# A change to a kernel

A Trainium2 kernel in raw Bass. Each change is traced through the code before it is run; then its result is given, and at the end why.

## The inputs

The reference program's inputs, by name, type and shape:

~~~text
L0_attn_x: float32 [4, 1024, 256]
L0_attn_W_xproj: float32 [130, 256]
L0_attn_dt_bias: float32 [2]
L0_attn_A_log: float32 [2]
L0_attn_D: float32 [2]
L0_ffn_w1: float32 [256, 1024]
L0_ffn_b1: float32 [1024]
L0_ffn_w2: float32 [1024, 256]
L0_ffn_b2: float32 [256]
L1_attn_Wqkv: float32 [256, 768]
L1_attn_bqkv: float32 [768]
L1_attn_Wout: float32 [256, 256]
L1_attn_bout: float32 [256]
L1_attn_omega: float32 [2, 16, 16, 32]
L1_attn_quad_nodes: float32 [2]
L1_attn_quad_weights: float32 [2]
L1_ffn_router_w: float32 [8, 256]
L1_ffn_expert_bias: float32 [8]
L1_ffn_w1: float32 [8, 512, 256]
L1_ffn_w3: float32 [8, 512, 256]
L1_ffn_w2: float32 [8, 256, 512]
L1_ffn_sw1: float32 [2, 512, 256]
L1_ffn_sw3: float32 [2, 512, 256]
L1_ffn_sw2: float32 [2, 256, 512]
~~~

## The kernel

This version passes the check below. Parts that the changes do not touch are left out, as marked.

~~~python
from contextlib import ExitStack
import numpy as np
import concourse.bass as bass
from concourse import mybir
F32 = mybir.dt.float32
I32 = mybir.dt.int32
ALU = mybir.AluOpType
ACT = mybir.ActivationFunctionType
AX = mybir.AxisListType
P = 128
BATCH, SEQ, D = 4, 1024, 256
KD = D // P
CHUNK = 128
STEPS = SEQ // CHUNK
# ... lines 15 to 18 left out
FD = MF * RF
PAIRS = HEADS1 // 2
VP = 32
# ... lines 22 to 68 left out
def wait(eng, sem, value):
    if not isinstance(value, int) or value > 0:
        eng.wait_ge(sem, value)
def in_pairs(eng, pairs, body):
# ... lines 73 to 76 left out
    with eng.Fori(1, pairs - 1) as j:
# ... lines 78 to 83 left out
def is_turn(j, k, n):
    return isinstance(j, int) and 2 * j + k == n
TINY = 1e-37
def next_weights(early):
    e = early[:]
    at = 2 * KD * 3 * D
    wq = e[:, 0:at].rearrange("p (t k n) -> p t k n", t=2, k=KD)
    wo = e[:, at:at + 2 * KD * D].rearrange("p (t k n) -> p t k n", t=2, k=KD)
    om = e[:, at + 2 * KD * D:].rearrange("p (t k n) -> p t k n", t=2, k=PAIRS)
    return wq, wo, om
def phase_mixer(nc, x, xt, w, per_head, masks, w1, b1, w2, b2, later, ident, x2, xg, zeros_done, arow, drow,
# ... lines 95 to 100 left out
    with ExitStack() as ctx:
# ... lines 102 to 114 left out
        after = sb("after", [P, NB * P])
# ... lines 116 to 173 left out
        LAST = STEPS - 1
# ... lines 175 to 178 left out
        def is_(i, n):
            return isinstance(i, int) and i == n
# ... lines 181 to 184 left out
        def has_ssd(i):
            return not isinstance(i, int) or 0 <= i < STEPS
        def second(i):
            return isinstance(i, int) and i == 1
# ... lines 189 to 192 left out
        def wait(eng, name, value):
            if not isinstance(value, int) or value > 0:
# ... lines 195 to 198 left out
        def turns_after(eng, body):
            body(1, 1)
            with eng.Fori(1, STEPS // 2 - 1) as j:
# ... lines 202 to 207 left out
        def _(sp):
# ... lines 209 to 245 left out
            def body(i, k):
                more = has_ssd(i) and (not isinstance(i, int) or i + 2 < STEPS)
                if more:
# ... lines 249 to 255 left out
                    if isinstance(i, int) and i == 0:
# ... lines 257 to 259 left out
                    if isinstance(i, int) and i == 0:
# ... lines 261 to 280 left out
        def _(gp):
# ... lines 282 to 287 left out
            def body(i, k):
                if not isinstance(i, int) or 1 <= i < STEPS:
                    clear(2 * i - 2)
                if not isinstance(i, int) or 1 <= i < STEPS - 1:
                    clear(2 * i - 1)
                for m in range(MT):
                    if has_ffn(i):
                        n = MT * (i - 1) + m
                        gp.wait_ge(s["hhi_ready"], n + 1)
                        wait(gp, "h_used", n - 3)
                        gp.tensor_tensor(hhl[:, m % 4, 1], h[:, m % 4], hhl[:, m % 4, 0].bitcast(F32), ALU.subtract).then_inc(s["hlo_ready"], 1)
                    if m == 4 and has_ssd(i):
                        gp.wait_ge(s["x1_ready"], i + 1)
                        wait(gp, "z_ready", i - 1)
                        gp.tensor_tensor(xb[:, k], x1[:], b2s[:].unsqueeze(1).to_broadcast([P, BATCH, D]), ALU.add).then_inc(s["xb_ready"], 1)
# ... lines 303 to 305 left out
        def _(pe):
# ... lines 307 to 344 left out
            def turn(i, kd):
# ... lines 346 to 348 left out
                elif not isinstance(i, int) or i + 1 < STEPS:
# ... lines 350 to 377 left out
            def body(i, k):
                ahead = has_ssd(i) and (not isinstance(i, int) or i + 1 < STEPS)
                for m in range(MT):
# ... lines 381 to 384 left out
                    if m == 2 and ahead:
                        if not isinstance(i, int) or i > 0:
# ... lines 387 to 405 left out
                    if m == 4 and isinstance(i, int) and i == 0:
# ... lines 407 to 413 left out
            def step_sizes(part, lo, hi):
                for n in range(lo, hi):
                    pe.wait_ge(first_in[n], 16)
                    for b in range(BATCH):
                        for kd in range(KD):
                            at = (n * BATCH + b) * HEADS0
                            mm = pe.matmul(ps[:, H + part, at:at + HEADS0], first_rows(n)[:, kd, b * P:(b + 1) * P], wsb[:, kd, 0:HEADS0],
# ... lines 421 to 448 left out
        def _(act):
# ... lines 450 to 483 left out
            def body(i, k):
                ahead = has_ssd(i) and (not isinstance(i, int) or i + 1 < STEPS)
# ... lines 486 to 545 left out
        def _(ve):
# ... lines 547 to 698 left out
            def body(i, k):
                ahead = has_ssd(i) and (not isinstance(i, int) or i + 1 < STEPS)
# ... lines 701 to 752 left out
def phase_attention(nc, x2, bqkv, bout, masks, x3, routed_w, wlo, ids, rows_out, x2_stored, x3_stored, early, x0, x0_in, fc, halves):
    with ExitStack() as ctx:
# ... lines 755 to 759 left out
        bq = sb("bqkv", [P, 3 * D])
        bo = sb("bout", [P, D])
        tri = sb("tri", [P, P])
        xr = x0
        xb = sb("xb", [P, BATCH, D])
        xts = sb("xts", [P, 2, KD, TOK], F32R)
        qk = sb("qk", [P, BATCH, 2 * D])
        sq = sb("sq", [P, BATCH, 2 * D])
        va = sb("va", [P, BATCH, HEADS1, VP])
        nrm = sb("nrm", [P, 2, BATCH * 2 * HEADS1])
        qkt = sb("qkt", [P, 2, 2 * KD, TOK], F32R)
        cf = sb("cf", [P, 2, 2, TOK])
        qf = sb("qf", [P, 4, TOK])
        kf = sb("kf", [P, 4, TOK])
        kr = sb("kr", [P, 2, BATCH, P])
        sm = sb("sm", [P, 2, 2, BATCH, P])
        state = sb("state", [P, PAIRS, BATCH, VP])
        ot = sb("ot", [P, PAIRS, 2 * P])
        den = sb("den", [P, 2, 4 * BATCH])
        cr = sb("cr", [P, BATCH, HEADS1, HD])
        ctxt = sb("ctxt", [P, 2, KD, TOK], F32R)
        z = sb("z", [P, BATCH, D])
        out = rows_out
        stats = sb("stats", [P, BATCH, 6])
        small = sb("small", [P, 6, BATCH])
        eraw = sb("eraw", [P, 2, EC])
        ehi = sb("ehi", [P, EC], F32R)
        elo = sb("elo", [P, EC], F32R)
        eraw_in = [sem(f"eraw_in{k}") for k in range(2)]
        elo_out = sem("elo_out")
        ehi_ready = sem("ehi_ready")
        elo_ready = sem("elo_ready")
        ps = ctx.enter_context(nc.psum_tensor("c_ps", [P, 8, 512], F32))
        names = ("weights_in", "bias_in", "ln_done", "fc_ready", "x_in", "res_in",
                 "x_done", "x_hi", "x_free", "sq_ready", "rnorm_ready", "qn_ready", "feat_done", "clip_done", "exp_done",
                 "score_done", "mask_done", "kt_done", "kr_ready", "pair_done", "state_new", "ot_ready", "xb_ready",
                 "stats_ready", "out_ready", "stored", "norm_own", "ln_own", "bo_own", "pre_own",
                 "halves_set", "norm_ready", "var_ready", "root_own")
        s = {n: sem(n) for n in names if n != "stored"}
        s["stored"] = x3_stored
        block = ctx.enter_context(nc.Block())
        HIGH, LOW, KBIAS, QBIAS, AMP, LNA, NONE = (slice(n, n + 1) for n in range(7))
        FB, SC, KT, OB, X = 0, 2, 4, 5, 6
        SU = 2 * P
        LAST = STEPS - 1
# ... lines 805 to 820 stand in the diff
        def first(i):
            return isinstance(i, int) and i == -1
        def step_of(i, name, a):
            return i + 1 if (name, a) in LATER else i - 1 if (name, a) in EARLIER else i
        def x_list(i):
            return [(t, point, name, a) for t in range(PAIRS) for point, name, a in SLOTS_OF_X[t] if is_step(step_of(i, name, a))]
        def x_before(i, kinds):
            def count(j):
                return sum(name in kinds for _, _, name, _ in x_list(j))
            if isinstance(i, int):
                return sum(count(j) for j in range(-1, i))
            return count(2) * i + (x_before(1, kinds) - count(1))
        ALL = ("FT", "FQ", "FV", "FN", "BO", "BC", "BW")
        def x_events(i):
            n, h = x_before(i, ALL), x_before(i, HI)
            found = []
            for t, point, name, a in x_list(i):
                found.append((t, point, name, a, n, h))
                n = n + 1
                h = h + (name in HI)
            return found
# ... lines 842 to 849 stand in the diff
            n = PAIRS * i + (t - lag)
            if isinstance(n, int) and not 0 <= n < PAIRS_ALL:
                return None
            return n, (t - lag) % PAIRS
        def everything(eng, body):
            body(-1)
            body(0)
            with eng.Fori(1, LAST) as i:
                body(i)
            body(LAST)
            body(STEPS)
        def wait(eng, name, value):
            if not isinstance(value, int) or value > 0:
                eng.wait_ge(s[name], value)
        @block.sync
        def _(sp):
            prime(sp, [s[n] for n in ("out_ready", "stored")])
            sp.dma_start(bq[:], bqkv.partition_broadcast(P)).then_inc(s["bias_in"], 16)
            sp.dma_start(tri[:], masks[0]).then_inc(s["weights_in"], 16)
            sp.dma_start(bo[:], bout.partition_broadcast(P)).then_inc(s["weights_in"], 16)
            sp.dma_start(xb[:], x2[0]).then_inc(s["res_in"], 16)
            def body(i):
                if is_step(i + 2) and (not isinstance(i, int) or i + 2 < STEPS):
                    sp.wait_ge(s["x_done"], x_index(i, "FT", 1) + 1)
                    sp.dma_start(xr[:], x2[i + 2]).then_inc(s["x_in"], 16)
                if is_step(i - 1) and (not isinstance(i, int) or i < STEPS):
                    sp.wait_ge(s["x_free"], x_index(i, "BW", 1) + 1)
                    sp.dma_start(xb[:], x2[i]).then_inc(s["res_in"], 16)
                if is_step(i - 1):
                    sp.wait_ge(s["out_ready"], PRIMED + i)
                    sp.dma_start(x3[i - 1], out[:]).then_inc(s["stored"], 16)
            body(-1)
            body(0)
            sp.wait_ge(x2_stored, PRIMED + 16 * STEPS)
            with sp.Fori(1, LAST - 1) as i:
                body(i)
            body(LAST - 1)
            body(LAST)
            body(STEPS)
        ew = routed_w.rearrange("p e n -> p (e n)")
        EN = EXPERTS * WCOLS // EC
# ... lines 891 to 898 stand in the diff
                    if not (isinstance(i, int) and i == 1 and c == 0):
                        gp.wait_ge(elo_out, 16 * n)
                    gp.tensor_tensor(elo[:], eraw[:, k], ehi[:].bitcast(F32), ALU.subtract).then_inc(elo_ready, 1)
                    gp.wait_ge(elo_ready, PRIMED + n + 1)
                    gp.dma_start(wlo[:, bass.ds(n * EC, EC)], elo[:].bitcast(F32)).then_inc(elo_out, 16)
                    if not (isinstance(i, int) and i == LAST - 1 and c >= EPER - 2):
                        gp.dma_start(eraw[:, k], ew[:, bass.ds(n * EC + 2 * EC, EC)]).then_inc(eraw_in[k], 16)
            def body(i):
                if is_step(i - 1):
# ... lines 908 to 914 stand in the diff
                        gp.wait_ge(s["x_free"], x_index(i, "FQ", 2 * half + 1) + 1)
                        bb = slice(2 * half, 2 * half + 2)
                        gp.tensor_tensor(sq[:, bb], qk[:, bb], qk[:, bb], ALU.mult).then_inc(s["sq_ready"], 1)
                    gp.wait_ge(s["norm_ready"], f + 1)
                    gp.tensor_tensor(nrm[:, 1, :], nrm[:, 0, :], halves[:], ALU.pow).then_inc(s["rnorm_ready"], 1)
                    for c in range(KD):
                        gp.wait_ge(s["rnorm_ready"], f + 1)
                        heads = lambda ap: ap.rearrange("p b (s c h d) -> p (b s) c h d", s=2, c=KD, d=HD)[:, :, c]
# ... lines 923 to 928 stand in the diff
                gp.wait_ge(s["var_ready"], i)
                gp.tensor_tensor(small[:, 3, :], small[:, 2, :], halves[:, 0:BATCH], ALU.pow).then_inc(s["root_own"], 1)
                gp.wait_ge(s["root_own"], i)
                gp.tensor_tensor(small[:, 5, :], small[:, 0, :], small[:, 3, :], ALU.mult).then_inc(s["stats_ready"], 1)
            gp.memset(halves[:], -0.5).then_inc(s["halves_set"], 1)
            gp.wait_ge(s["halves_set"], 1)
            prime(gp, [elo_ready])
            for k in range(2):
                gp.dma_start(eraw[:, k], ew[:, k * EC:(k + 1) * EC]).then_inc(eraw_in[k], 16)
            body(-1)
            body(0)
            gp.wait_ge(s["weights_in"], WEIGHTS)
            body(1)
            with gp.Fori(2, LAST - 1) as i:
                body(i)
            body(LAST - 1)
            body(LAST)
            body(STEPS)
            gp.wait_ge(elo_out, 16 * EN)
        @block.tensor
        def _(pe):
            def split3(out_ap, lhs, rhs, kds):
                for kd in range(kds):
                    for q, (lp, rp) in enumerate(PARTS):
                        mm = pe.matmul(out_ap, lhs(lp, kd), rhs(rp, kd), start=kd == 0 and q == 0, stop=kd == kds - 1 and q == 2)
                return mm
            def x_step(i, name, a, n):
                step = step_of(i, name, a)
                xp = x_bank(i, name, a)
                before = {("FQ", 0): ("FT", 1), ("BC", 1): ("BO", 3), ("BW", 0): ("BC", 1)}.get((name, a))
                fresh = n - 1
                if before is not None:
                    order = [(m, b) for _, _, m, b, _, _ in x_events(i)]
                    if order.index((name, a)) - order.index(before) < 2:
                        fresh = n
                wait(pe, "x_free", fresh)
                if name == "FT":
                    if a == 0:
                        if first(i):
                            pe.wait_ge(x0_in, 16)
                        else:
                            pe.wait_ge(s["x_in"], 16 * step)
                    for b in range(BATCH):
                        mm = pe.transpose(ps[:, xp, b * P:(b + 1) * P], xr[:, b, a * P:(a + 1) * P], ids[:])
                elif name == "FQ":
# ... lines 974 to 979 left out
                elif name == "FN":
# ... lines 981 to 983 left out
                elif name == "BO":
# ... lines 985 to 998 left out
            def x_steps(i, t, point):
                for _, _, name, a, n, _ in x_at(i, t, point):
                    x_step(i, name, a, n)
            def features(i, t):
                n, _ = pair(i, t, 0)
                if t % 4 == 0:
                    k1 = (i - 1, 2) if t == 0 else (i, 3)
                    pe.wait_ge(s["x_free"], x_index(k1[0], "FN", k1[1]) + 1)
                wait(pe, "clip_done", n)
                rows = [slice(2 * HD * at, 2 * HD * (at + 1)) for at in (t % 4, (t + 1) % 4)]
# ... lines 1009 to 1027 left out
            def context(i, n, u):
# ... lines 1029 to 1039 left out
                for b in range(BATCH):
                    for h in range(2):
                        at, f = FD * (b % 2) + VP * h, slice(FD * h, FD * (h + 1))
                        pe.matmul(ps[at:at + VP, OB, (b // 2) * P:(b // 2 + 1) * P], state[f, u, b, :],
                                  qf[f, u % 4, b * P:(b + 1) * P], start=b < 2, stop=False, skip_group_check=True)
                for k in range(2):
                    for b in (2 * k, 2 * k + 1):
                        for h in range(2):
                            at = FD * (b % 2) + VP * h
                            mm = pe.matmul(ps[at:at + VP, OB, k * P:(k + 1) * P], va[:, b, 2 * u + h, :],
                                           sm[:, u % 2, h, b, :], start=False, stop=True, skip_group_check=True)
                mm.then_inc(s["pair_done"], 1)
            def body(i):
                for t in range(PAIRS):
                    if pair(i, t, 0) is not None:
                        features(i, t)
                    x_steps(i, t, A_)
                    if pair(i, t, 1) is not None:
                        scores(*pair(i, t, 1))
                        turn_keys(*pair(i, t, 1))
                    x_steps(i, t, B_)
                    if pair(i, t, 2) is not None:
                        context(i, *pair(i, t, 2))
                    x_steps(i, t, C_)
            everything(pe, body)
        @block.scalar
        def _(act):
            act.activation(fc[:, LNA], fc[:, QBIAS], ACT.Ln).then_inc(s["ln_done"], 1)
            def x_high(i, t, point):
                for _, _, name, a, n, h in x_at(i, t, point):
                    if name in HI:
                        act.wait_ge(s["x_done"], n + 1)
                        dst = {"FT": xts, "FN": qkt, "BC": ctxt}[name][:, 0, a, :]
                        act.activation(dst, ps[:, x_bank(i, name, a), :], ACT.Copy).then_inc(s["x_hi"], 1)
            def exponentials(n, u):
                act.wait_ge(s["clip_done"], n + 1)
                wait(act, "pair_done", n - 3)
                for q, (dst, bias) in enumerate(((qf, QBIAS), (kf, KBIAS))):
                    act.activation(dst[:, u % 4, :], cf[:, u % 2, q], ACT.Exp, bias=fc[:, bias]).then_inc(s["exp_done"], 1)
            def key_rows(n, u):
                act.wait_ge(s["kt_done"], n + 1)
                wait(act, "pair_done", n - 1)
                act.activation(kr[:, u % 2].rearrange("p b f -> p (b f)"), ps[:, KT, :], ACT.Copy).then_inc(s["kr_ready"], 1)
            def context_out(i, n, u):
                act.wait_ge(s["pair_done"], n + 1)
                act.activation(ot[:, u], ps[:, OB, 0:2 * P], ACT.Copy).then_inc(s["ot_ready"], 1)
            def expert_high(i, c):
                n = (i - 1) * EPER + c
                k = c % 2
                act.wait_ge(eraw_in[k], 16 * ((i - 1) * EPER // 2 + c // 2 + 1))
                act.wait_ge(elo_ready, PRIMED + n)
                act.activation(ehi[:], eraw[:, k], ACT.Copy).then_inc(ehi_ready, 1)
            def normalise(i):
                act.wait_ge(s["stats_ready"], i)
                act.wait_ge(x2_stored, PRIMED + 16 * STEPS)
                act.wait_ge(s["stored"], PRIMED + 16 * (i - 1))
                for b in range(BATCH):
                    last = act.activation(out[:, b, :], z[:, b, :], ACT.Identity, bias=small[:, 5, b:b + 1], scale=small[:, 3, b:b + 1])
                last.then_inc(s["out_ready"], 1)
            def body(i):
# ... lines 1100 to 1119 stand in the diff
            pre.mark(ve.memset(state[:], 0.0))
            pre.link(ve.memset(va[:], 0.0))
            pre.mark(ve.memset(va[:, :, :, HD:HD + 1], 1.0))
            ve.wait_ge(s["ln_done"], 1)
            pre.link(ve.tensor_tensor(fc[:, QBIAS], fc[:, LNA], fc[:, KBIAS], ALU.add))
            ve.tensor_tensor(fc[:, QBIAS], fc[:, QBIAS], fc[:, NONE], ALU.add).then_inc(s["fc_ready"], 1)
            def x_evac(i, t, point):
                for _, _, name, a, n, h in x_at(i, t, point):
                    step = step_of(i, name, a)
                    src = ps[:, x_bank(i, name, a), :]
                    if name in HI:
                        dst = {"FT": xts, "FN": qkt, "BC": ctxt}[name]
                        ve.wait_ge(s["x_hi"], h + 1)
                        ins = ve.tensor_tensor(dst[:, 1, a, :], src, dst[:, 0, a, :].bitcast(F32), ALU.subtract)
                    else:
                        ve.wait_ge(s["x_done"], n + 1)
                        if name == "FQ":
                            if first(i) and a == 0:
                                ve.wait_ge(s["bias_in"], 16)
                            if a == 0:
                                wait(ve, "qn_ready", 2 * step)
                            ins = ve.tensor_tensor(qk[:, a, :], src, bq[:, 0:2 * D], ALU.add)
                        elif name == "FV":
                            wait(ve, "pair_done", PAIRS * step)
                            v_bias = bq[:, 2 * D:].rearrange("p (h d) -> p h d", h=HEADS1).unsqueeze(1).to_broadcast([P, 2, HEADS1, HD])
                            ins = ve.tensor_tensor(va[:, 2 * a:2 * a + 2, :, 0:HD], src.rearrange("p (b h d) -> p b h d", b=2, h=HEADS1),
                                                   v_bias, ALU.add)
                        elif name == "BO":
                            ch = Chain(ve, s["bo_own"], 2)
                            ch.turn(4 * step + a)
                            got = src.rearrange("p (n w) -> p n w", w=VP)
                            ch.link(ve.tensor_scalar(den[:, 0], got[:, :, HD], 1e-6, None, ALU.max))
                            ch.link(ve.reciprocal(den[:, 1], den[:, 0]))
                            ch.end()
                            ins = ve.tensor_tensor(cr[:, :, 4 * a:4 * a + 4, :].rearrange("p b (q h) d -> p q b h d", q=2),
                                                   got[:, :, 0:HD].rearrange("p (q b h) d -> p q b h d", q=2, h=2),
                                                   den[:, 1].rearrange("p (q b h) -> p q b h", q=2, h=2).unsqueeze(4).to_broadcast(
                                                       [P, 2, BATCH, 2, HD]), ALU.mult)
                        else:
                            if a == 0:
                                ve.wait_ge(s["xb_ready"], step + 1)
                                ve.wait_ge(s["out_ready"], PRIMED + step)
                            ins = ve.tensor_tensor(z[:, 2 * a:2 * a + 2].rearrange("p b d -> p (b d)"), src,
                                                   xb[:, 2 * a:2 * a + 2].rearrange("p b d -> p (b d)"), ALU.add)
# ... lines 1164 to 1174 left out
                ve.wait_ge(s["ot_ready"], n + 1)
                held = state[:, u].rearrange("p b w -> p (b w)")
                ve.tensor_tensor(held, ps[:, OB, SU:SU + BATCH * VP], held, ALU.add).then_inc(s["state_new"], 1)
            nv = nrm[:, 0, :]
            NORM_OWN = 2
            def squares(ch, f, half):
                ve.wait_ge(s["sq_ready"], 2 * f + half + 1)
                per = BATCH * HEADS1
                ch.mark(ve.tensor_reduce(nv[:, half * per:(half + 1) * per],
                                         sq[:, 2 * half:2 * half + 2].rearrange("p b (n d) -> p (b n) d", d=HD), AX.X, ALU.add))
            def norms(ch):
                ch.wait()
                ve.tensor_scalar(nv, nv, 1e-24, None, ALU.max).then_inc(s["norm_ready"], 1)
                ch.end()
            mean, half_, v = (small[:, k, :] for k in range(3))
            LN_OWN = 4 + 3 + 3
            def row_stats(ch, i):
                ve.wait_ge(s["x_free"], x_index(i, "BW", 1) + 1)
                for b in range(BATCH):
                    ch.mark(ve.bn_stats(stats[:, b, :], z[:, b, :]))
            def row_moments(ch):
                ch.wait()
                ch.mark(ve.tensor_tensor(mean, stats[:, :, 1], stats[:, :, 4], ALU.add))
                ch.mark(ve.tensor_tensor(half_, stats[:, :, 1], stats[:, :, 4], ALU.subtract))
                ch.link(ve.tensor_tensor(v, stats[:, :, 2], stats[:, :, 5], ALU.add))
                ch.mark(ve.tensor_scalar(mean, mean, -0.5, None, ALU.mult))
                ch.mark(ve.tensor_tensor(half_, half_, half_, ALU.mult))
                ch.link(ve.tensor_scalar(v, v, 1.0 / D, EPS, ALU.mult, ALU.add))
                ve.scalar_tensor_tensor(v, half_, 0.25, v, ALU.mult, ALU.add).then_inc(s["var_ready"], 1)
                ch.end()
            def body(i):
                norm = Chain(ve, s["norm_own"], NORM_OWN)
                rows = Chain(ve, s["ln_own"], LN_OWN)
                front, back = is_step(i + 1), is_step(i - 1)
                if front:
                    norm.turn(i + 1)
                if back:
                    rows.turn(i - 1)
                for t in range(PAIRS):
                    if pair(i, t, 0) is not None:
                        clip(*pair(i, t, 0))
                    x_evac(i, t, A_)
                    if isinstance(i, int) and i == 0 and t == 1:
                        ve.wait_ge(s["weights_in"], WEIGHTS)
# ... lines 1219 to 1231 stand in the diff
                        row_stats(rows, i)
                    if back and t == 7:
                        row_moments(rows)
            everything(ve, body)
def phase_shared(nc, x3, x3_stored, xs_stored, ids, rows_out, sw, rw, rb, masks, xs, routed_w, wall, wall_in, pos, pay, tile_expert, tile_expert_f, zeros_done, xg):
    E = EXPERTS
    with ExitStack() as ctx:
        def sb(name, shape, dt=F32):
            return ctx.enter_context(nc.sbuf_tensor("d_" + name, shape, dt))
        def sem(name):
            return ctx.enter_context(nc.semaphore("d_" + name))
        whl = sb("whl", [P, 2, SHARED, WCOLS], F32R)
        tri = sb("tri", [P, P])
        ones = sb("ones", [P, P])
        xr = sb("xr", [P, 2, BATCH, XW])
        xhl = sb("xhl", [P, 2, 2, KD, TOK], F32R)
        xts = sb("xts", [P, KD, TOK])
        act_h = sb("act_h", [P, 2, TOK])
        g = sb("g", [P, 2, TOK])
        ghl = sb("ghl", [P, 4, 2, TOK], F32R)
        z = rows_out
        ps = ctx.enter_context(nc.psum_tensor("d_ps", [P, 8, 512], F32))
        names = ("consts_in", "iota_set", "raw_hi", "raw_lo", "turned", "xhi_ready", "xlo_ready", "xt_ready", "logits_done", "lg_ready",
                 "h_done", "silu_done", "g_ready", "ghi_ready", "glo_ready", "g_used", "z_ready", "paid", "stage_in", "staged",
                 "diff_ready", "ex_ready", "sel_ready", "sums_done", "sums_read", "routed", "own")
        s = {n: sem(n) for n in names}
        s["stored"] = xs_stored
        NCH = SHARED * WCOLS // (BATCH * D)
        x_in = [sem(f"x_in{k}") for k in range(2)]
        raw_in = [sem(f"raw_in{n}") for n in range(NCH)]
        rows_in = [sem(f"rows_in{n}") for n in range(2, STEPS)]
        scattered = [sem(f"scattered{k}") for k in range(2)]
        block = ctx.enter_context(nc.Block())
        CC = BATCH * D
        NM = SHARED * HM
        PAIR = STEPS // 2
        ROWS = 16 * BATCH * TOPK
        T, H, O = 0, 2, 6
        BIG = 3.0e38
        assert W3AT == CC and W2AT == 2 * CC
        swf = sw.rearrange("p e n -> p (e n)")
        whlf = whl[:].rearrange("p t e n -> p t (e n)")
        spare = lambda e, lo, n: wall[:, e, lo:lo + n]
        both = wall[:].rearrange("p e n -> p (e n)")
# ... lines 1276 to 1293 left out
        lg, cand, oh0, oh1, incl, tmp = (small(TILES, E) for _ in range(6))
# ... lines 1295 to 1310 left out
        def _(sp):
# ... lines 1312 to 1358 left out
        def _(gp):
# ... lines 1360 to 1384 left out
        def _(pe):
# ... lines 1386 to 1426 left out
            def body(j, k):
                i = 2 * j + k
                zeroth, first = is_turn(j, k, 0), is_turn(j, k, 1)
                pe.wait_ge(s["xhi_ready"], i + 1)
                pe.wait_ge(s["xlo_ready"], i + 1)
                for m in range(NM):
                    n = NM * i + m
                    e, tile = m // HM, m % HM
                    if zeroth and tile == 0:
                        pe.wait_ge(s["raw_lo"], 3 * e + 2)
                    wait(pe, s["g_ready"], n - 1)
                    for w, at in enumerate((W1AT, W3AT)):
                        for q in range(3 * KD):
                            kd, (xp, wp) = q // 3, PARTS[q % 3]
                            lo = at + kd * HID + tile * P
                            mm = pe.matmul(ps[:, H + 2 * (m % 2) + w, :], whl[:, wp, e, lo:lo + P], xhl[:, k, xp, kd, :],
                                           start=q == 0, stop=q == 3 * KD - 1)
                        mm.then_inc(s["h_done"], 1)
                    if zeroth:
                        logits(m)
                        if m + 1 < STEPS:
                            turn_for_logits(m + 1)
                    elif first:
                        if m == 4:
                            sums()
                    if m >= 2:
                        down(i, m - 2, zeroth)
                    elif not zeroth:
                        down(i - 1, NM + m - 2)
# ... lines 1456 to 1461 left out
        def _(act):
# ... lines 1463 to 1472 left out
            def body(j, k):
                i = 2 * j + k
                zeroth, first = is_turn(j, k, 0), is_turn(j, k, 1)
                for m in range(NM):
                    n = NM * i + m
                    act.wait_ge(s["h_done"], 2 * n + 1)
                    wait(act, s["g_ready"], n - 1)
                    act.activation(act_h[:, m % 2], ps[:, H + 2 * (m % 2), :], ACT.Silu).then_inc(s["silu_done"], 1)
                    act.wait_ge(s["g_ready"], n + 1)
                    wait(act, s["g_used"], n - 3)
                    act.activation(ghl[:, m % 4, 0], g[:, m % 2], ACT.Copy).then_inc(s["ghi_ready"], 1)
                    if zeroth and m < 3:
                        high(3 + m)
                    if zeroth and m + 1 < STEPS:
                        copy_turned(m + 1)
                    if first and m == 3:
                        act.wait_ge(s["diff_ready"], 1)
                        act.activation(ex, idx, ACT.Exp).then_inc(s["ex_ready"], 1)
# ... lines 1491 to 1495 left out
        def _(ve):
# ... lines 1497 to 1518 left out
            def largest(k):
                ch.link(V.tensor_reduce(m_[:, k], lg, AX.X, ALU.max))
                ch.link(V.tensor_tensor(cand, lg, by_t(m_[:, k]), ALU.is_lt))
                ch.link(V.scalar_tensor_tensor(cand, cand, float(E), by_e(iota), ALU.mult, ALU.add))
            def chosen(k):
                ch.link(V.tensor_reduce(idx, cand, AX.X, ALU.min))
# ... lines 1525 to 1558 left out
            def groups_of_experts():
                ch.link(V.tensor_tensor(te, gidx.unsqueeze(2).to_broadcast([P, GROUPS + 1, E]),
                                        cnt[:, 2].unsqueeze(1).to_broadcast([P, GROUPS + 1, E]), ALU.is_ge))
                ch.link(V.tensor_reduce(tf, te, AX.X, ALU.add))
                ch.mark(V.tensor_scalar(tile_expert[:], tf, float(E - 1), None, ALU.min))
                ch.mark(V.tensor_scalar(tile_expert_f[:], tf, float(E - 1), None, ALU.min))
            def places():
# ... lines 1566 to 1568 left out
                for k in range(TOPK):
                    ch.link(V.tensor_tensor(cand, incl, ohs[k], ALU.mult))
                    ch.link(V.tensor_reduce(posf[:, k], cand, AX.X, ALU.add))
                ch.link(V.tensor_scalar(pos[:], posf, -1.0, None, ALU.add))
                ve.sem_inc(s["routed"], 1)
            def output(i, k, before):
                ve.wait_ge(s["g_used"], NM * (i + 1))
                if not isinstance(i, int) or i >= 2:
# ... lines 1577 to 1583 left out
            def body(j, k):
                i = 2 * j + k
                zeroth, first = is_turn(j, k, 0), is_turn(j, k, 1)
                for m in range(NM):
# ... lines 1588 to 1623 left out
                    elif m == 5 and not zeroth and not is_turn(j, k, STEPS - 1):
                        split_kept(i + 1, 1 - k, kept[:, i - 1] if isinstance(i, int) else kept[:, bass.ds(i - 1, 1)].rearrange("p i k n -> p (i k) n"))
# ... lines 1626 to 1635 left out
def phase_experts(nc, wall, wall_in, wlo, tile_expert, tile_expert_f, ids, xg, xs, xs_stored):
    SB = SLOT // P
    with ExitStack() as ctx:
# ... lines 1639 to 1671 left out
        def _(sp):
# ... lines 1673 to 1682 left out
            def body(j, k):
                i = 2 * j + k
                if not is_turn(j, k, GROUPS - 1):
                    e = expert_of(sp, i + 1)
                    wait(sp, s["h_done"], HM * i)
                    up_low(e, 1 - k)
                    wait(sp, s["g_used"], HM * i)
                    down_low(e, 1 - k)
                if not isinstance(i, int) or i + 2 < GROUPS:
                    sp.wait_ge(s["turned"], i + 1)
                    sp.dma_start(xr[:, k], xgv[i + 2]).then_inc(x_in[k], 16)
            in_turns(sp, GROUPS, body)
        @block.gpsimd
        def _(gp):
# ... lines 1697 to 1705 left out
            def body(j, k):
                i = 2 * j + k
                if not is_turn(j, k, GROUPS - 1):
                    e = expert_of(gp, i + 1)
                    wait(gp, s["g_used"], HM * i)
                    high(e, 1 - k)
                if not is_turn(j, k, 0):
                    add_rows(i - 1, 1 - k)
# ... lines 1714 to 1720 left out
        def _(act):
# ... lines 1722 to 1732 left out
            def body(j, k):
                i = 2 * j + k
                last = is_turn(j, k, GROUPS - 1)
                for m in range(HM):
                    n = HM * i + m
                    act.wait_ge(s["h_done"], n + 1)
                    wait(act, s["g_ready"], n - 3)
                    act.activation(act_h[:, m], ps[:, H + m, 0:SLOT], ACT.Silu).then_inc(s["silu_done"], 1)
                    if m == 2 and not is_turn(j, k, 0):
                        wait(act, scattered, 16 * SB * (i - 1))
                        output(i - 1, 1 - k)
                    if m == 1 and not last:
                        wait(act, s["h_done"], HM * i)
                        high(expert_of(act, i + 1), 1 - k)
                    act.wait_ge(s["g_ready"], n + 1)
                    wait(act, s["g_used"], n - 3)
                    act.activation(ghl[:, m, 0], g[:, m], ACT.Copy).then_inc(s["ghi_ready"], 1)
# ... lines 1750 to 1753 left out
        def _(pe):
# ... lines 1755 to 1775 left out
            def body(j, k):
                i = 2 * j + k
                for m in range(HM):
                    n = HM * i + m
                    if m == 0:
                        pe.wait_ge(s["xhi_ready"], i + 1)
                        pe.wait_ge(s["xlo_ready"], i + 1)
                        pe.wait_ge(s["whi_dve"], i + 1)
                        pe.wait_ge(s["whi_act"], i + 1)
                        pe.wait_ge(up_lo_in[k], 16 * (j + 1))
                    wait(pe, s["g_ready"], n - 3)
                    for w, at in enumerate((W1AT, W3AT)):
                        for q in range(3 * KD):
                            kd, (xp, wp) = q // 3, PARTS[q % 3]
                            lo = at + kd * HID + m * P
                            mm = pe.matmul(ps[:, H + m, w * SLOT:(w + 1) * SLOT], whl[:, k, wp, lo:lo + P], xhl[:, k, xp, kd, :],
                                           start=q == 0, stop=q == 3 * KD - 1)
                    mm.then_inc(s["h_done"], 1)
                    if m == 1 and not is_turn(j, k, GROUPS - 1):
                        turn(1 - k, i + 1, j + k + 1)
                    if m >= 2:
                        down(i, k, m - 2, j)
                    elif not is_turn(j, k, 0):
                        down(i - 1, 1 - k, m + 2)
# ... lines 1800 to 1804 left out
        def _(ve):
# ... lines 1806 to 1809 left out
            def x_high(i, k):
                ve.wait_ge(s["turned"], i + 1)
                wait(ve, s["h_done"], HM * (i - 1))
                ve.tensor_copy(xhl[:, k, 0], turned_rows(i, k)).then_inc(s["xhi_ready"], 1)
# ... lines 1814 to 1829 left out
            x_high(0, 0)
            x_low(0, 0)
            def body(j, k):
                i = 2 * j + k
                last = is_turn(j, k, GROUPS - 1)
                if not last:
                    e = expert_of(ve, i + 1)
                for m in range(HM):
                    n = HM * i + m
                    ve.wait_ge(s["silu_done"], n + 1)
                    wait(ve, s["ghi_ready"], n - 3)
                    wait(ve, s["glo_ready"], n - 3)
                    ve.tensor_tensor(g[:, m], ps[:, H + m, SLOT:2 * SLOT], act_h[:, m], ALU.mult).then_inc(s["g_ready"], 1)
                    if m == 0 and not last:
                        wait(ve, s["h_done"], HM * i)
                        high(e, 1 - k)
                    if m == 1 and not last:
                        x_high(i + 1, 1 - k)
                    if m == 2 and not last:
                        x_low(i + 1, 1 - k)
                    if m == 3 and is_turn(j, k, 0):
                        slots()
                    ve.wait_ge(s["ghi_ready"], n + 1)
                    ve.tensor_tensor(ghl[:, m, 1], g[:, m], ghl[:, m, 0].bitcast(F32), ALU.subtract).then_inc(s["glo_ready"], 1)
            in_turns(ve, GROUPS, body)
def phase_combine(nc, xs, out, halves):
    HALF = STEPS // 2
    with ExitStack() as ctx:
# ... lines 1858 to 1871 left out
        def _(sp):
# ... lines 1873 to 1882 left out
        def _(act):
# ... lines 1884 to 1899 left out
        def _(gp):
# ... lines 1901 to 1907 left out
        def _(ve):
# ... lines 1909 to 1933 left out
def build_program(nc, A, out):
# ... lines 1935 to 1945 left out
    with ExitStack() as ctx:
# ... lines 1947 to 1958 left out
        with ExitStack() as front:
            with ExitStack() as place:
                first_rows = sb("first_rows", [P, STEPS - 2, KD, TOK], ctx=place)
            early = sb("early", [P, 2 * KD * 3 * D + 2 * KD * D + 2 * PAIRS * P], F32R, ctx=front)
            x0 = sb("x0", [P, BATCH, D], ctx=front)
            fc = sb("fc", [P, 7], ctx=front)
            ns = sb("ns", [P, 4, P], ctx=front)
            nsi = sb("nsi", [P, P], I32, ctx=front)
# ... lines 1967 to 2029 left out
~~~

## The check

Each version is built for the chip and then run in the instruction-level simulator with its race detector on. The run must end, and the outputs must be finite and agree with the reference within bounds. A version can fail by a data race, a semaphore race, a deadlock, NaN or inf, wrong values, a read of memory that it has not written, or a refusal by the build. The simulator fills memory that was never written with NaN and refuses most reads of bytes that still belong to an earlier tile. The race detector takes semaphore waits and drains, with what follows from them, as order. Queue order serves between TensorE's matmuls and transposes, except in the row-tile case below; on another engine it does not order a compute instruction's write after an earlier compute instruction's read, whatever the distance. It also counts as data races, when nothing orders them, two engines on one PSUM bank and 32-partition quadrant, reads included; two matmuls from different row tiles of one tiling mode into one bank and quadrant; and two Pool instructions in which different Q7 cores both read or both write the same 16 partitions, the cores being counted from each operand's start partition. A wait on an engine's compute instruction covers its earlier compute instructions. Most reads of SBUF or PSUM bytes last written under another tensor's name are refused, padding included.

## Change 1, to the kernel above

~~~diff
--- before.py
+++ after.py
@@ -805,16 +805,16 @@
         PAIRS_ALL = PAIRS * STEPS
         WEIGHTS = 16 * 2
         A_, B_, C_ = range(3)
-        SLOTS_OF_X = {0: ((A_, "FN", 1), (B_, "FN", 3), (C_, "BO", 2)),
+        SLOTS_OF_X = {0: ((B_, "FN", 3), (C_, "BO", 2)),
                       1: ((A_, "BC", 0), (C_, "FV", 0), (C_, "FV", 1)),
                       2: ((A_, "BO", 3), (B_, "FT", 0), (C_, "FT", 1)),
                       3: ((A_, "BC", 1), (B_, "FQ", 0), (C_, "FQ", 1)),
                       4: ((A_, "BW", 0), (B_, "FQ", 2), (C_, "FQ", 3)),
                       5: ((A_, "BW", 1), (C_, "BO", 0)),
-                      6: ((C_, "BO", 1),),
-                      7: ((B_, "FN", 0), (C_, "FN", 2))}
+                      6: ((A_, "BO", 1), (C_, "FN", 0)),
+                      7: ((A_, "FN", 2), (C_, "FN", 1))}
         HI = ("FT", "FN", "BC")
-        LATER = (("FT", 0), ("FT", 1), ("FQ", 0), ("FQ", 1), ("FQ", 2), ("FQ", 3), ("FN", 0), ("FN", 2))
+        LATER = (("FT", 0), ("FT", 1), ("FQ", 0), ("FQ", 1), ("FQ", 2), ("FQ", 3), ("FN", 0), ("FN", 1), ("FN", 2))
         EARLIER = (("BO", 2), ("BO", 3), ("BC", 0), ("BC", 1), ("BW", 0), ("BW", 1))
         def is_step(n):
             return not isinstance(n, int) or 0 <= n < STEPS
@@ -842,8 +842,8 @@
         def x_index(i, name, a):
             return next(n for _, _, m, b, n, _ in x_events(i) if (m, b) == (name, a))
         def x_bank(i, name, a):
-            position = [(m, b) for _, _, m, b, _, _ in x_events(i)].index((name, a))
-            return X + position % 2
+            at = i if isinstance(i, int) else 2
+            return X + next(n for _, _, m, b, n, _ in x_events(at) if (m, b) == (name, a)) % 2
         def x_at(i, t, point):
             return [x for x in x_events(i) if x[0] == t and x[1] == point]
         def pair(i, t, lag):
@@ -891,8 +891,8 @@
         EPER = EN // (LAST - 1)
         @block.gpsimd
         def _(gp):
-            def split_expert_weights(i):
-                for c in range(EPER):
+            def split_expert_weights(i, chunks):
+                for c in chunks:
                     n = (i - 1) * EPER + c
                     k = c % 2
                     gp.wait_ge(ehi_ready, n + 1)
@@ -908,7 +908,7 @@
                     gp.wait_ge(s["res_in"], 16 * i)
                     gp.tensor_tensor(xb[:], xb[:], bo[:].unsqueeze(1).to_broadcast([P, BATCH, D]), ALU.add).then_inc(s["xb_ready"], 1)
                 if not isinstance(i, int) or 1 <= i < LAST:
-                    split_expert_weights(i)
+                    split_expert_weights(i, range(EPER - 1))
                 if is_step(i + 1):
                     f = i + 1
                     for half in range(2):
@@ -923,6 +923,8 @@
                         gp.tensor_tensor(heads(sq[:]), heads(qk[:]),
                                          nrm[:, 1, :].rearrange("p (m c h) -> p m c h", c=KD, h=HEADS1 // KD)[:, :, c].unsqueeze(3).to_broadcast(
                                              [P, 2 * BATCH, HEADS1 // KD, HD]), ALU.mult).then_inc(s["qn_ready"], 1)
+                if not isinstance(i, int) or 1 <= i < LAST:
+                    split_expert_weights(i, range(EPER - 1, EPER))
                 if is_step(i - 1):
                     row_roots(i)
             def row_roots(i):
@@ -1100,20 +1102,28 @@
                 for t in range(PAIRS):
                     if isinstance(i, int) and i == 0 and t == 0:
                         act.wait_ge(s["fc_ready"], 1)
+                    x_high(i, t, A_)
                     if pair(i, t, 0) is not None:
                         exponentials(*pair(i, t, 0))
-                    x_high(i, t, A_)
                     if pair(i, t, 1) is not None:
                         key_rows(*pair(i, t, 1))
                     x_high(i, t, B_)
                     if pair(i, t, 2) is not None:
                         context_out(i, *pair(i, t, 2))
+                    if t == 0 and is_step(i - 2):
+                        normalise(i - 1)
                     x_high(i, t, C_)
                     if 1 <= t <= EPER and (not isinstance(i, int) or 1 <= i < LAST):
                         expert_high(i, t - 1)
-                if is_step(i - 1):
+                if isinstance(i, int) and i == STEPS:
                     normalise(i)
-            everything(act, body)
+            body(-1)
+            body(0)
+            body(1)
+            with act.Fori(2, LAST) as i:
+                body(i)
+            body(LAST)
+            body(STEPS)
         @block.vector
         def _(ve):
             pre = Chain(ve, s["pre_own"], 0)
@@ -1219,13 +1229,13 @@
                     if pair(i, t, 1) is not None:
                         mask(*pair(i, t, 1))
                     x_evac(i, t, B_)
+                    if front and t == 4:
+                        squares(norm, i + 1, 0)
                     if front and t == 5:
                         squares(norm, i + 1, 1)
                     if pair(i, t, 2) is not None:
                         new_state(*pair(i, t, 2))
                     x_evac(i, t, C_)
-                    if front and t == 4:
-                        squares(norm, i + 1, 0)
                     if front and t == 5:
                         norms(norm)
                     if back and t == 6:
~~~

### Trace

1. The hunks, in order.
   - `SLOTS_OF_X`: FN1 goes from t=0 A to t=7 C and joins `LATER`. BO1 goes from t=6 C to t=6 A, FN0 from t=7 B to t=6 C, FN2 from t=7 C to t=7 A. This touches `qkt`, `ot`, `cr` and PSUM banks 6 and 7.
   - `x_bank`: the bank parity comes from the global event number, with i=2 standing in for a loop index.
   - Pool: `split_expert_weights` takes chunk ranges, and the last chunk moves behind the `qn_ready` writes (`eraw`, `ehi`, `elo`).
   - Scalar: the A-point `x_high` moves before `exponentials`. `normalise(i-1)` moves to t=0 of the next body. Body 1 is peeled.
   - Vector: `squares(norm, i + 1, 0)` moves before `new_state` at t=4.

2. Event counts. Body -1 holds FT0, FT1, FQ0..3, FN0, FN2, FN1, which is 9 events, n=0..8. Body 0 holds FN3, FV0, FV1, FT0, FT1, FQ0..3, BO0, BO1, FN0, FN2, FN1, which is 14, n=9..22. A full body holds 20, and body 1 starts at 23. Body 7 starts at 23+120=143 and has 11. Body 8 starts at 154 and has 6.

3. Does the parity taken at i=2 serve every loop trip? Body 2 starts at 43, odd, and body 1 at 23, odd; 20 per trip keeps the parity. Scalar now sees body 1 as an int and gets 23, while PE sees a symbol and gets 43: the same bank. `fresh = n - 1` waits for event n-2, the previous user of bank n%2, across body boundaries too. The bank is therefore free before every write, and Scalar and Vector read the one PE wrote.

4. `x_index(i-1, "FN", 2)` in `features` at t=0: a symbolic i of 1 must give body 0's real number. The formula gives 23-20=3 as a base, and FN2 stands at position 18, so 21. Body 0 counts 9+12=21. It agrees, because the six missing EARLIER events all precede it. Waiting for 22 also covers FN0.

5. Is FN1's new write of `qkt[:, :, 1]` racing the old step's readers? `features` has its wait at t%4==0, with (i-1, FN2) for the first half and (i, FN3) for the second, so t=4..7 use the later pair of chunks. FN1 is transposed at t=7 C, after `features(i, 7)` in the same PE queue. Scalar waits `x_done` n+1, and a wait on a PE instruction covers its earlier ones; Vector then waits `x_hi`. The next reader, t=4 of the next body, waits for FN3, whose number lies above FN1's. FN0 at t=6 C and FN2 at t=7 A replace chunks last read at t=3. No race.

6. FN sources. The order FN0, FN2, FN1, FN3 is the old one, so the `qn_ready` values rise as before; the FN lines 981-983 are left out. `sq` is overwritten by Pool only after `x_free` passes FQ1, which is later than FN3. That covers FN1 as well.

7. BO1 at t=6 A. It covers heads 4..7, pairs 2 and 3. Pair 3 has its context at t=5 C and `context_out` at Scalar's t=5, both ahead. BO3 has the same lag: pair 7 at the next t=1, BO3 at t=2 A. The order BO0..BO3 keeps `ch.turn(4 * step + a)`. In body 8, BC0 is n=155 and waits 154, so BO1 of body 7 (n=153) is out. The special distances hold: FT1 to FQ0 is 2 in a full body, and 1 in body -1, where `fresh = n`.

8. Can Scalar hang by taking `x_high` A first? The high events at A are BC0 (t=1), BC1 (t=3) and FN2 (t=7). PE issues each after `features(t)`, which needs `clip_done` only of t-1. None of the printed waits needs `exponentials(t)`. FN2 needs BO1 evacuated, which Vector does at t=6 A. `x_hi` is still counted in event order. This closes.

9. Pool's split. The chunk order and n are unchanged, so `elo_out`, `elo_ready` and `eraw_in` keep their values. `k = c % 2` together with `EPER // 2` wants an even EPER. The earlier code, which passes, waited on every chunk before `sq_ready`, while Vector waited for it at t=4. Scalar's t=5 `exponentials` needs Vector's `clip` at t=5, so EPER can be at most 4.
   With 4, chunks 0..2 need Scalar at t=1..3. Vector at t=4 after B then waits for work that depends only on its own t≤3 and on FQ1 (t=3 C). Chunk 3 needs Scalar's t=4, and Pool reaches it after `qn_ready`; FN0..FN1 do not wait for it.
   Chunk 0 of the next body on Scalar waits for `elo_ready` of chunk 3, which Pool completes before `row_roots`. No cycle. `elo` is still guarded by `elo_out`.

10. Vector's half 0 before `new_state`. Its input needs FQ0 and FQ1 only. FQ3 at t=4 C follows, then Pool's second half, then `squares` 1 and `norms` at t=5. The chain order is the same, mark, mark, wait.

11. `normalise` counts. Body 2 calls 1, body 7 calls 6, body 8 calls 7 at t=0 and 8 at its end; body 1 calls none, since `is_step(-1)` is false. `Fori(2, LAST)` runs 2..6, so every call from 1 to 8 occurs once.

12. Is `z` overwritten before the delayed read? Vector's BW0 in body i has `ve.wait_ge(s["out_ready"], PRIMED + step)` with step i-1, which is `normalise(i-1)`, now at Scalar's t=0 of the same body. BW0 is at t=4, so the wait can be met and it orders the read. `small[:, 3]` and `small[:, 5]` are rewritten by `row_roots(i)` after `var_ready` i, which Vector raises after that same wait. The Trainium skill says same-engine waits are often required, and Pool keeps its `root_own` wait.

13. Does `normalise(i-1)` at t=0 close a cycle? It needs `stats_ready` i-1: Pool's end of body i-1, which needs Vector's `row_moments` at t=7, after FN1's evacuation, which needs Scalar's t=7 `x_hi`. All of these precede. It also needs `stored` at PRIMED+16(i-2), and SP issued that store after `out_ready` PRIMED+i-2. SP now stalls in body i-1 until Scalar's t=0 of body i. It has already issued that body's `xr` and `xb` loads, and its next load waits for FT1 at t=2. In body 8, BW0 waits for `normalise(7)` at t=0: reachable.

14. Weighing. No fault emerged. The riskiest new access is FN1's early write of `qkt[:, :, 1]`, closed by `act.wait_ge(s["x_done"], n + 1)` behind `features(i, 7)` in PE order. Next comes the delayed read of `z`, closed by the `out_ready` wait before BW0. The left-out FN and BO lines keep a small doubt. The forecast is that the version passes.

Verdict before the run: it passes the check (chance of passing: 86 in 100).

### Result

The version passed the check. It also gave the right result on a Trainium2 chip.

## Why change 1 passed

A near version failed with a data race:

~~~text
PsumBankConflict: PSUM bank conflict (core 0): Activation READ(c_ps) and the earlier PE WRITE(c_ps) both use PSUM bank 6, partitions 0-31, and nothing orders them: the earlier instruction is PE instruction #1600 and engine Activation is only synchronized with PE instructions through #1590.
Prior Instruction I-3985 :  PE Matmult out=[dt.float32@c_ps_set+3456:[[4096, 128], [1, 128]]] in=[dt.float32@ident_set:[[128, 128], [1, 128]], dt.float32@c_sq_set+1920:[[2048, 128], [1, 128]]] start_tensor_calc=True stop_tensor_calc=True is_transpose=True tile_size=(128, 128) tile_position=(0, 0)  update:S[c_x_done]++1
[cut]
~~~

From that version to this one:

~~~diff
--- before.py
+++ after.py
@@ -843,6 +843,6 @@
             return next(n for _, _, m, b, n, _ in x_events(i) if (m, b) == (name, a))
         def x_bank(i, name, a):
-            position = [(m, b) for _, _, m, b, _, _ in x_events(i)].index((name, a))
-            return X + position % 2
+            at = i if isinstance(i, int) else 2
+            return X + next(n for _, _, m, b, n, _ in x_events(at) if (m, b) == (name, a)) % 2
         def x_at(i, t, point):
             return [x for x in x_events(i) if x[0] == t and x[1] == point]
~~~

The easiest place to break was the PSUM bank at a body boundary. Moving FN1 into `LATER` gives body -1 nine events (n=0..8) and body 7 eleven, where both counts were even before. `wait(pe, "x_free", fresh)` with `fresh = n - 1` covers events up to n-2 only, so consecutive events must take different banks.

The new `x_bank` takes the parity of the global number. FN1 (n=8) gets bank 6 and FN3 of body 0 (n=9) gets bank 7. Standing in 2 for a loop index is sound because loop bodies have 20 events each: body 1 starts at 23, body 2 at 43.

The near version used the position inside the body. FN1 is at position 8 and FN3 at position 0, both bank 6, and FN3 waits only for `x_free` 8. The message shows it. Output offset 3456 = 6·512+384 is bank 6, b=3; source offset 1920 in `sq` = 3·512+384 is chunk 3, so the PE write is FN3's last transpose. The Activation read is likely FN1's copy; the message does not name its event. Body 7 to 8 would share a bank too (BO1 at position 10, BO2 at 0), not run.

The rule, one bank and quadrant needing order between engines, is in the message and the Trainium skill's PSUM page.

The trace in hindsight. The forecast was right. Step 3 decided it: parity of the global number, with `fresh = n - 1` freeing the bank's previous user across bodies. It rests on step 2's counts (9, 14, 20, 11, 6), which recount correctly, as do 21 in step 4 and 153 to 155 in step 7. Step 14 ranks FN1's early write of `qkt` as riskiest, while the near version broke in the bank choice that step 3 had closed. Steps 6, 7 and 8 lean partly on left-out FN, BO and `features` lines; step 9 bounds EPER because its value is not printed. The pass settles those doubts for this check, and the chip run gave the right result.

To carry over. When events move between loop bodies and two PSUM banks alternate under a wait that covers events up to n-2, recount each peeled body: an odd count breaks a parity taken from the position inside the body, while the global number keeps alternating as long as the loop body's count is even.
